# A change to a kernel

A Trainium2 kernel in raw Bass for eight cores. Each change is traced through the code before it is run; then its result is given, and at the end why.

## The inputs

From the reference program:

~~~python
kernel_name = 'mk_seq_postln_d1_jaxref_1024_a2efdd'
def setup_inputs(seed: int = 0):
    np.random.seed(seed)
    _w = jnp.asarray
    def _L0_attn_setup():
        import jax, jax.numpy as jnp
        import numpy as np
        B, T, D, H = (64, 512, 1024, 1024)
        key = jax.random.key(seed)
        k1, k2, k3 = jax.random.split(key, 3)
        scale = 0.02
        return {'x': jax.random.normal(k1, (B, T, D), dtype=jnp.float32), 'Wi': jax.random.normal(k2, (H, D), dtype=jnp.float32) * scale, 'bi': jnp.zeros((H,), dtype=jnp.float32), 'Wh': jax.random.normal(k3, (H, H), dtype=jnp.float32) * scale, 'bh': jnp.zeros((H,), dtype=jnp.float32)}
    _L0_attn_in = _L0_attn_setup()
    def _L0_ffn_setup():
        import jax, jax.numpy as jnp
        import numpy as np
        TOP_K = 4
        N_GROUP = 4
        TOPK_GROUP = 2
        ROUTED_SCALING = 1.0
        def _route(x_flat, gate_weight, e_bias):
            T = x_flat.shape[0]
            E = gate_weight.shape[0]
            logits = jnp.einsum('th,eh->te', x_flat, gate_weight)
            scores = jax.nn.sigmoid(logits)
            scores_for_choice = scores + e_bias[None, :]
            grp = scores_for_choice.reshape(T, N_GROUP, E // N_GROUP)
            top2, _ = jax.lax.top_k(grp, 2)
            group_scores = top2.sum(axis=-1)
            _, group_idx = jax.lax.top_k(group_scores, TOPK_GROUP)
            group_mask = jax.nn.one_hot(group_idx, N_GROUP, dtype=scores.dtype).sum(axis=1)
            score_mask = jnp.repeat(group_mask, E // N_GROUP, axis=1)
            tmp_scores = jnp.where(score_mask > 0, scores_for_choice, 0.0)
            _, topk_idx = jax.lax.top_k(tmp_scores, TOP_K)
            topk_weight = jnp.take_along_axis(scores, topk_idx, axis=1)
            denom = topk_weight.sum(axis=-1, keepdims=True) + 1e-20
            topk_weight = topk_weight / denom * ROUTED_SCALING
            return (topk_idx, topk_weight)
        key = jax.random.key(seed)
        k1, k2, k3, k4, k5 = jax.random.split(key, 5)
        B, S, H, I, E = (1, 2048, 1024, 512, 16)
        hidden_states = jax.random.normal(k1, (B, S, H), dtype=jnp.float32)
        gate_weight = jax.random.normal(k2, (E, H), dtype=jnp.float32) * (1.0 / np.sqrt(H))
        e_bias = jnp.zeros((E,), dtype=jnp.float32)
        gate_proj = jax.random.normal(k3, (E, I, H), dtype=jnp.float32) * 0.02
        up_proj = jax.random.normal(k4, (E, I, H), dtype=jnp.float32) * 0.02
        down_proj = jax.random.normal(k5, (E, H, I), dtype=jnp.float32) * 0.02
        return {'hidden_states': hidden_states, 'gate_weight': gate_weight, 'e_bias': e_bias, 'gate_proj': gate_proj, 'up_proj': up_proj, 'down_proj': down_proj}
    _L0_ffn_in = _L0_ffn_setup()
    _d = {
        "L0_attn_x": _L0_attn_in["x"],
        "L0_attn_Wi": _L0_attn_in["Wi"],
        "L0_attn_bi": _L0_attn_in["bi"],
        "L0_attn_Wh": _L0_attn_in["Wh"],
        "L0_attn_bh": _L0_attn_in["bh"],
        "L0_ffn_gate_weight": _L0_ffn_in["gate_weight"],
        "L0_ffn_e_bias": _L0_ffn_in["e_bias"],
        "L0_ffn_gate_proj": _L0_ffn_in["gate_proj"],
        "L0_ffn_up_proj": _L0_ffn_in["up_proj"],
        "L0_ffn_down_proj": _L0_ffn_in["down_proj"],
    }
    _x0 = _d["L0_attn_x"]
    _d["L0_attn_x"] = jax.random.normal(jax.random.fold_in(jax.random.key(seed), 1), (8, 2048, 1024), dtype=_x0.dtype)
    del _x0
    return _d
~~~

## The kernel

This version passes the check below. Parts that the changes do not touch are left out, as marked.

~~~python
import numpy as np
from contextlib import ExitStack
import concourse.bass as bass
import concourse.mybir as mybir
from concourse.bass_utils import run_bass_kernel_spmd
F32 = mybir.dt.float32
F16 = mybir.dt.float16
I32 = mybir.dt.int32
AF = mybir.ActivationFunctionType
OP = mybir.AluOpType
AX = mybir.AxisListType
D = 1024
T = 2048
NE = 16
II = 512
KC = D // 128
BIG = 65536.0
NT = 256
NTILE = T // NT
NSUB = T // 128
HR = 512
NP = 24
NS = 3
PSZ = 8192
FEAT = np.arange(D).reshape(4, 8, 32).transpose(1, 0, 2).reshape(D)
class Lane:
    def __init__(self, gen):
        self.gen = gen
        self.due = next(gen, None)
    def go(self, now):
        if self.due is None or self.due > now:
            return False
        self.due = next(self.gen, None)
        return True
def build_nc():
    nc = bass.Bass("TRN2", target_bir_lowering=False)
    x_fm = nc.dram_tensor("x_fm", [D, T], F32, kind="ExternalInput")
    wiT = nc.dram_tensor("wiT", [D, D], F32, kind="ExternalInput")
    whT = nc.dram_tensor("whT", [D, D], F32, kind="ExternalInput")
    b_in = nc.dram_tensor("b_in", [2, D], F32, kind="ExternalInput")
    gwT = nc.dram_tensor("gwT", [D, NE], F32, kind="ExternalInput")
    ebias = nc.dram_tensor("ebias", [1, NE], F32, kind="ExternalInput")
    moe_w = nc.dram_tensor("moe_w", [NP, 128, PSZ], F32, kind="ExternalInput")
    ident = nc.dram_tensor("ident", [128, 128], F16, kind="ExternalInput")
    invD_in = nc.dram_tensor("invD_in", [128, 128], F16, kind="ExternalInput")
    cidx_in = nc.dram_tensor("cidx_in", [128, 36], F32, kind="ExternalInput")
    w16 = nc.dram_tensor("w16", [NP, 128, PSZ], F16, kind="Internal")
    outT = nc.dram_tensor("outT", [D, T], F32, kind="ExternalOutput")
    es = ExitStack()
    with es:
        def sb(name, shape, dt):
            return es.enter_context(nc.sbuf_tensor(name, shape, dt))
        def psum(name):
            return es.enter_context(nc.psum_tensor(name, [128, 512], F32))
        def sem(name):
            return es.enter_context(nc.semaphore(name))
        id_sb = sb("id_sb", [128, 128], F16)
        invD_sb = sb("invD_sb", [128, 128], F16)
        cidx = sb("cidx", [128, 36], F32)
        eb_bc = sb("eb_bc", [128, NE], F32)
        gwT16 = sb("gwT16", [128, KC * NE], F16)
        bi_bc = sb("bi_bc", [128, 256], F32)
        warm = sb("warm", [128, 1], F32)
        wiT16 = sb("wiT16", [128, KC * D], F16)
        whT16 = sb("whT16", [128, KC * D], F16)
        x16 = [sb(f"x16_{i}", [128, KC * NT], F16) for i in range(2)]
        xi = [sb(f"xi{i}", [128, 256], F32) for i in range(2)]
        hist = sb("hist", [128, KC * HR], F16)
        h0 = sb("h0", [128, KC], F16)
        zt = [sb(f"zt{i}", [128, 128], F32) for i in range(2)]
        ru = [sb(f"ru{i}", [128, KC * NT], F32) for i in range(3)]
        u16 = [sb(f"u16_{i}", [128, KC * NT], F16) for i in range(2)]
        r16s = sb("r16s", [128, KC * 128], F16)
        r2s = sb("r2s", [128, KC * 128], F16)
        st_sb = sb("st_sb", [128, 256], F32)
        m2_sb = sb("m2_sb", [128, 128], F32)
        rs_sb = sb("rs_sb", [128, 128], F32)
        r16b = sb("r16b", [128, KC * NT], F16)
        r2b = sb("r2b", [128, KC * NT], F16)
        st2_sb = sb("st2_sb", [128, 512], F32)
        m22_sb = sb("m22_sb", [128, 256], F32)
# ... lines 82 to 84 left out
        R = [sb(f"rtR{i}", [128, 16], F32) for i in range(4)]
        G = [sb(f"rtG{i}", [128, 4], F32) for i in range(3)]
        H = [sb(f"rtH{i}", [128, 1], F32) for i in range(2)]
        comb16 = sb("comb16", [128, NE], F16)
        wbc = [sb(f"wbc{i}", [128, NE * NT], F16) for i in range(2)]
        s1 = [sb(f"s1_{i}", [128, NT], F32) for i in range(4)]
        s1w = [sb(f"s1w{i}", [128, NT], F32) for i in range(4)]
        act16 = sb("act16", [128, 64 * NT], F16)
        wsl = [sb(f"wsl{i}", [128, PSZ], F16) for i in range(NS)]
        zp = [psum(f"z{i}") for i in range(3)]
        xps = psum("xps")
        mps = psum("mps")
        pp = [psum(f"pp{i}") for i in range(3)]
        s_cst, s_wi, s_wh, s_gw, s_bias = sem("cst"), sem("wi"), sem("wh"), sem("gw"), sem("bias")
        s_x16 = [sem(f"x16l{i}") for i in range(2)]
        s_xl = [sem(f"xl{i}") for i in range(2)]
        s_cast = [sem(f"cast{i}") for i in range(NP)]
        s_wl = [sem(f"wl{i}") for i in range(NS)]
        s_h0, s_z, s_ta, s_tb, s_ha, s_hb = sem("h0r"), sem("z"), sem("ta"), sem("tb"), sem("ha"), sem("hb")
        s_xp, s_xi, s_xs, s_z0 = sem("xp"), sem("xi"), sem("xs"), sem("z0")
        s_m, s_mev = sem("m"), sem("mev")
        s_pr, s_r2 = sem("pr"), sem("r2")
        s_vc, s_rs, s_sub, s_un, s_u16, s_cb = sem("vc"), sem("rs"), sem("sub"), sem("un"), sem("u16r"), sem("cb")
        s_gu, s_sl, s_sw, s_act, s_dn, s_y = sem("gu"), sem("sl"), sem("sw"), sem("act"), sem("dn"), sem("y")
        s_p2, s_rs2, s_sub2, s_o, s_out = sem("p2"), sem("rs2"), sem("sub2"), sem("o"), sem("out")
        def cols(t, cc, n, lo, w, width):
            return bass.AP(t, cc * width + lo, [[t.shape[1], 128], [width, n], [1, w]])
        def rep(t, n, lo, w):
            return bass.AP(t, lo, [[t.shape[1], 128], [0, n], [1, w]])
        def h_chunk(t, b):
            if t == 0:
                return bass.AP(h0, b, [[KC, 128], [0, 32]])
            return bass.AP(hist, b * HR + (t - 1) % HR, [[KC * HR, 128], [0, 32]])
        unit_at, dn_at, st_at, lg_at, wb_at, ln2_at = {}, {}, {}, {}, {}, {}
        m_of = {}
        span = {}
        with nc.Block() as blk:
            @blk.tensor
            def _(te):
                def xi_mm(n, kc):
                    j = n // 8
                    for g in range(4):
                        mi = te.matmul(out=xps[32 * g:32 * g + 32, 0:256],
                                       lhsT=x16[j % 2][:, kc * NT + 32 * (n % 8): kc * NT + 32 * (n % 8) + 32],
                                       rhs=wiT16[:, kc * D + 256 * g: kc * D + 256 * (g + 1)],
                                       start=(kc == 0), stop=(kc == KC - 1),
                                       tile_position=(0, 32 * g), skip_group_check=True)
                        if kc == 0 and g == 0 and n > 0:
                            mi._wait_ge(s_xi, n)
                    if kc == KC - 1:
                        mi.then_inc(s_xp, 1)
                now = 0
                def moe():
                    for k in range(NTILE):
                        for q in range(64):
                            e, ic = divmod(q, 4)
                            n = NP * k + e
                            for half in range(2):
                                for kc in range(KC):
                                    yield (NT * (k + 1) + L_TILE if q == 0 and half == 0 and kc == 0 else 0)
                                    if half == 0 and kc == 0:
                                        if q == 0:
                                            te.wait_ge(s_u16, 4 * (k + 1))
                                        if ic == 0:
                                            te.wait_ge(s_wl[n % NS], 16 * (n // NS + 1))
                                    mi = te.matmul(out=pp[q % 3][:, NT * half:NT * (half + 1)],
                                                   lhsT=wsl[n % NS][:, 4096 * half + II * kc + 128 * ic:
                                                                    4096 * half + II * kc + 128 * (ic + 1)],
                                                   rhs=u16[k % 2][:, NT * kc:NT * (kc + 1)],
                                                   start=(kc == 0), stop=(kc == KC - 1), skip_group_check=True)
                                    if half == 0 and kc == 0:
                                        if q >= 3:
                                            mi._wait_ge(s_act, 64 * k + q - 2)
                                        elif k > 0:
                                            mi._wait_ge(s_y, 8 * (k - 1) + 6 + q)
                            mi.then_inc(s_gu, 1)
                            unit_at[k, q] = now
                        for h in range(KC):
                            n = NP * k + 16 + h
                            for i in range(64):
                                yield 0
                                if i == 0:
                                    te.wait_ge(s_wl[n % NS], 16 * (n // NS + 1))
                                mi = te.matmul(out=pp[(h + 1) % 3][:, 0:NT], lhsT=wsl[n % NS][:, 128 * i:128 * (i + 1)],
                                               rhs=act16[:, NT * i:NT * (i + 1)],
                                               start=(i == 0), stop=(i == 63), skip_group_check=True)
                                if h == 0 and i == 0:
                                    mi._wait_ge(s_act, 64 * k + 62)
                                elif h == 0 and i >= 62:
                                    mi._wait_ge(s_act, 64 * k + i + 1)
                                elif h >= 3 and i == 0:
                                    mi._wait_ge(s_y, 8 * k + h - 2)
                            mi.then_inc(s_dn, 1)
                            dn_at[k, h] = now
                def small():
                    m = 0
                    for k in range(NTILE):
                        for half in range(2):
                            j = 2 * k + half
                            s0 = 128 * (j + 1)
                            for kc in range(KC):
                                for src, lo in ((r16s, 0), (r2s, 128)):
                                    yield s0 + L_ST
                                    if kc == 0 and lo == 0:
                                        te.wait_ge(s_r2, j + 1)
                                    mi = te.matmul(out=mps[:, lo:lo + 128], lhsT=invD_sb[:, :],
                                                   rhs=src[:, 128 * kc:128 * (kc + 1)],
                                                   start=(kc == 0 and lo == 0), stop=(kc == KC - 1),
                                                   skip_group_check=True)
                                    if kc == 0 and lo == 0 and m > 0:
                                        mi._wait_ge(s_mev, m)
                            mi.then_inc(s_m, 1)
                            m_of["st", j] = m
                            m += 1
                            st_at[j] = now
                            for kc in range(KC):
                                yield s0 + L_LG
                                if kc == 0:
                                    te.wait_ge(s_u16, 2 * (j + 1))
                                mi = te.matmul(out=mps[:, 0:NE],
                                               lhsT=u16[k % 2][:, NT * kc + 128 * half: NT * kc + 128 * (half + 1)],
                                               rhs=gwT16[:, NE * kc:NE * (kc + 1)],
                                               start=(kc == 0), stop=(kc == KC - 1), skip_group_check=True)
                                if kc == 0:
                                    mi._wait_ge(s_mev, m)
                            mi.then_inc(s_m, 1)
                            m_of["lg", j] = m
                            m += 1
                            lg_at[j] = now
                            for w in range(4):
                                for i in range(4):
                                    yield s0 + L_WB + 2 * w
                                    if w == 0 and i == 0:
                                        te.wait_ge(s_cb, j + 1)
                                    mi = te.matmul(out=mps[:, 128 * i:128 * (i + 1)],
                                                   lhsT=bass.AP(comb16, 4 * w + i, [[NE, 128], [0, 128]]),
                                                   rhs=id_sb[:, :], start=True, stop=True, skip_group_check=True)
                                    if i == 0:
                                        mi._wait_ge(s_mev, m)
                                mi.then_inc(s_m, 1)
                                m_of["wb", j, w] = m
                                m += 1
                                wb_at[j, w] = now
                        if k > 0:
                            yield from ln2(k - 1, m, NT * (k + 1) + L_TILE + L_LN2)
                            m += 1
                    yield from ln2(NTILE - 1, m, 10 ** 6)
                def ln2(k, m, due):
                    for kc in range(KC):
                        for src, lo in ((r16b, 0), (r2b, NT)):
                            yield due
                            assert (k, KC - 1) in dn_at
                            if kc == 0 and lo == 0:
                                te.wait_ge(s_mev, m)
                            mi = te.matmul(out=mps[:, lo:lo + NT], lhsT=invD_sb[:, :],
                                           rhs=src[:, NT * kc:NT * (kc + 1)],
                                           start=(kc == 0 and lo == 0), stop=(kc == KC - 1), skip_group_check=True)
                            if lo == 0:
                                mi._wait_ge(s_p2, 8 * k + kc + 1)
                    mi.then_inc(s_m, 1)
                    m_of["st2", k] = m
                    ln2_at[k] = now
                te.wait_ge(s_cst, 16 * 12)
                te.wait_ge(s_wi, 16)
                for kc in range(KC):
                    if kc == 0:
                        te.wait_ge(s_x16[0], 16)
                    xi_mm(0, kc)
                te.wait_ge(s_wh, 16)
                te.wait_ge(s_gw, 16)
                te.wait_ge(s_h0, 1)
                for i in range(3):
                    for g in range(4):
                        mi = te.matmul(out=zp[i][32 * g:32 * g + 32, 0:256], lhsT=h_chunk(0, 0),
                                       rhs=whT16[:, 0:256], start=True, stop=False,
                                       tile_position=(0, 32 * g), skip_group_check=True)
# ... lines 261 to 263 left out
                while now < T or main.due is not None or side.due is not None:
                    if now < T:
                        t = now
                        for b in range(KC):
                            for g in range(4):
                                mi = te.matmul(out=zp[t % 3][32 * g:32 * g + 32, 0:256],
# ... lines 270 to 272 left out
                                               skip_group_check=True)
                                if t == 0 and b == 0 and g == 0:
                                    mi._wait_ge(s_xs, 1)
                                if t > 0 and b == 0 and g == 0:
                                    mi._wait_ge(s_ha, t)
                                if t > 0 and b == 4 and g == 0:
                                    mi._wait_ge(s_hb, t)
                        mi.then_inc(s_z, 1)
                        n = t // 32 + 1
                        if n < T // 32 and 8 <= t % 32 < 16:
                            if n % 8 == 0 and t % 32 == 8:
                                te.wait_ge(s_x16[(n // 8) % 2], 16 * (n // 16 + 1))
                            xi_mm(n, t % 32 - 8)
                    room += FILL if now < T else FILL_END
                    while room > 0:
                        if side.go(now):
                            room -= 0.5
                        elif main.go(now):
                            room -= 1.0
                        else:
                            room = 0.0
                    if main.due is None and side.due == 10 ** 6:
                        while side.due is not None:
                            side.go(10 ** 6)
                    now += 1
                span["steps"] = now
            @blk.scalar
            def _(sc):
                def silu():
                    for k in range(NTILE):
                        for q in range(64):
                            yield unit_at[k, q] + 1
                            sc.activation(out=s1[q % 4][:, :], in_=pp[q % 3][:, 0:NT],
                                          func=AF.Silu)._wait_ge(s_gu, 64 * k + q + 1).then_inc(s_sl, 1)
                def evac():
                    for k in range(NTILE):
                        for half in range(2):
                            j = 2 * k + half
                            yield st_at[j] + 1
                            sc.activation(out=st_sb[:, :], in_=mps[:, 0:256], func=AF.Copy
                                          )._wait_ge(s_m, m_of["st", j] + 1).then_inc(s_mev, 1)
                            for p in range(2):
                                yield lg_at[j] - 4 + 2 * p
                                sc.activation(out=cols(u16[k % 2], 4 * p, 4, 128 * half, 128, NT),
                                              in_=cols(ru[k % 3], 4 * p, 4, 128 * half, 128, NT),
                                              func=AF.Copy)._wait_ge(s_un, 2 * j + p + 1).then_inc(s_u16, 1)
                            yield lg_at[j] + 1
                            sc.activation(out=th_sb[:, :], in_=mps[:, 0:NE], func=AF.Tanh, scale=0.5
                                          )._wait_ge(s_m, m_of["lg", j] + 1).then_inc(s_mev, 1)
                            for w in range(4):
                                yield wb_at[j, w] + 1
                                sc.activation(out=cols(wbc[k % 2], 4 * w, 4, 128 * half, 128, NT),
                                              in_=mps[:, :].rearrange("p (e t) -> p e t", e=4),
                                              func=AF.Copy)._wait_ge(s_m, m_of["wb", j, w] + 1).then_inc(s_mev, 1)
                        if k > 0:
                            yield from evac2(k - 1)
                    yield from evac2(NTILE - 1)
                def evac2(k):
                    yield ln2_at[k] + 1
                    sc.activation(out=st2_sb[:, :], in_=mps[:, :], func=AF.Copy
                                  )._wait_ge(s_m, m_of["st2", k] + 1).then_inc(s_mev, 1)
                sc.activation(out=warm[:, :], in_=warm[:, :], func=AF.Silu)._wait_ge(s_h0, 1)
                main, side = Lane(silu()), Lane(evac())
                now = 0
                while now < T or main.due is not None or side.due is not None:
                    if now < T:
                        t = now
                        sc.activation(out=bass.AP(hist, t % HR, [[KC * HR, 128], [HR, 4]]),
                                      in_=bass.AP(zt[0], 0, [[128, 128], [32, 4]]),
                                      func=AF.Tanh)._wait_ge(s_ta, t + 1).then_inc(s_ha, 1)
                        sc.activation(out=bass.AP(hist, 4 * HR + t % HR, [[KC * HR, 128], [HR, 4]]),
                                      in_=bass.AP(zt[1], 0, [[128, 128], [32, 4]]),
                                      func=AF.Tanh)._wait_ge(s_tb, t + 1).then_inc(s_hb, 1)
                        main.go(now) or side.go(now)
                    else:
                        main.go(now)
                        side.go(now)
                    now += 1
            @blk.vector
            def _(v):
                vc = 0
                def xi_out():
                    for n in range(1, T // 32):
                        yield 32 * (n - 1) + 17
                        v.tensor_tensor(out=xi[n % 2][:, :], in0=xps[:, 0:256], in1=bi_bc[:, :],
                                        op=OP.add)._wait_ge(s_xp, n + 1).then_inc(s_xi, 1)
                def moe():
                    for k in range(NTILE):
                        for q in range(64):
                            yield unit_at[k, q] + 2
                            v.tensor_tensor(out=act16[:, NT * q:NT * (q + 1)], in0=pp[q % 3][:, NT:2 * NT],
                                            in1=s1w[q % 4][:, :], op=OP.mult
                                            )._wait_ge(s_sw, 64 * k + q + 1).then_inc(s_act, 1)
                        for h in range(KC):
                            yield dn_at[k, h] + 1
                            v.tensor_tensor(out=ru[k % 3][:, NT * h:NT * (h + 1)], in0=pp[(h + 1) % 3][:, 0:NT],
                                            in1=ru[k % 3][:, NT * h:NT * (h + 1)], op=OP.add
                                            )._wait_ge(s_dn, 8 * k + h + 1).then_inc(s_y, 1)
                def ln1():
                    for k in range(NTILE):
# ... lines 373 to 397 left out
                def tick():
                    nonlocal vc
                    vc += 1
                def rsqrt(var, y, w, s_last, per):
                    def done(i):
                        i._wait_ge(s_vc, vc).then_inc(s_vc, 1)
                        tick()
# ... lines 405 to 424 left out
                def route(j):
                    def done(i):
                        i._wait_ge(s_vc, vc).then_inc(s_vc, 1)
                        tick()
# ... lines 429 to 474 left out
                    ts(out=comb16[:, :], in0=R[2][:, :], scalar1=H[1][:, 0:1], scalar2=None,
                       op0=OP.mult)._wait_ge(s_vc, vc).then_inc(s_cb, 1)
                def ln2():
                    for k in range(NTILE):
                        yield ln2_at[k] + 2
                        v.tensor_tensor(out=m22_sb[:, :], in0=st2_sb[:, 0:NT], in1=st2_sb[:, 0:NT], op=OP.mult
                                        )._wait_ge(s_mev, m_of["st2", k] + 1).then_inc(s_vc, 1)
                        tick()
                        v.scalar_tensor_tensor(out=m22_sb[:, :], in0=st2_sb[:, NT:2 * NT], scalar=1e-5, in1=m22_sb[:, :],
                                               op0=OP.add, op1=OP.subtract
                                        )._wait_ge(s_vc, vc).then_inc(s_vc, 1)
                        tick()
                        yield from rsqrt(m22_sb, rs2_sb, st2_sb[:, NT:2 * NT], s_rs2, 2)
                        for p in range(4):
                            yield 0
                            a = cols(ru[k % 3], 2 * p, 2, 0, NT, NT)
                            v.tensor_tensor(out=a, in0=a, in1=rep(st2_sb, 2, 0, NT),
                                            op=OP.subtract).then_inc(s_sub2, 1)
                        for p in range(4):
                            yield 0
                            a = cols(ru[k % 3], 2 * p, 2, 0, NT, NT)
                            if p == 0:
                                v.wait_ge(s_rs2, k + 1)
                            v.tensor_tensor(out=a, in0=a, in1=rep(rs2_sb, 2, 0, NT),
                                            op=OP.mult)._wait_ge(s_sub2, 4 * k + p + 1).then_inc(s_o, 1)
                v.memset(warm[:], 0.0)
                v.memset(h0[:], 0.0).then_inc(s_h0, 1)
                v.wait_ge(s_cst, 16 * 12)
                v.tensor_tensor(out=bi_bc[:], in0=bi_bc[:, :], in1=rs2_sb[:, :], op=OP.add).then_inc(s_bias, 1)
                v.wait_ge(s_bias, 1)
                v.tensor_tensor(out=xi[0][:, :], in0=xps[:, 0:256], in1=bi_bc[:, :],
                                op=OP.add)._wait_ge(s_xp, 1).then_inc(s_xi, 1)
                def seed(t):
                    return v.stream_shuffle(out=zp[t % 3][:, 0:256], in_=xi[(t // 32) % 2][:, :], mask=[t % 32] * 32)
                v.wait_ge(s_z0, 1)
                seed(0)._wait_ge(s_xi, 1).then_inc(s_xs, 1)
                seed(1)
                xil, main, side, fin = Lane(xi_out()), Lane(moe()), Lane(ln1()), Lane(ln2())
                now = 0
                while now < T or main.due is not None or side.due is not None or fin.due is not None:
                    if now < T:
                        t = now
                        v.transpose(out=zt[0][:, :], in_=zp[t % 3][:, 0:128])._wait_ge(s_z, t + 1).then_inc(s_ta, 1)
                        v.transpose(out=zt[1][:, :], in_=zp[t % 3][:, 128:256]).then_inc(s_tb, 1)
                        if t + 2 < T:
                            seed(t + 2)
                        main.go(now) or xil.go(now) or side.go(now) or fin.go(now)
                    else:
                        main.go(now)
                        side.go(now)
                        fin.go(now)
                    now += 1
            @blk.gpsimd
            def _(gp):
                x_v = x_fm[:].rearrange("(c p) t -> p c t", p=128)
                def load_x16(j):
                    gp.dma_start(out=x16[j % 2][:].rearrange("p (c t) -> p c t", c=KC),
                                 in_=x_v[:, :, NT * j:NT * (j + 1)]).then_inc(s_x16[j % 2], 16)
                def load_x(j):
                    k, half = divmod(j, 2)
                    if k >= 3 and half == 0:
                        gp.wait_ge(s_out, 16 * (k - 2))
                    gp.dma_start(out=cols(ru[k % 3], 0, KC, 128 * half, 128, NT),
                                 in_=x_v[:, :, 128 * j:128 * (j + 1)]).then_inc(s_xl[j % 2], 16)
                def resid():
                    for j in range(NSUB):
                        k, half = divmod(j, 2)
                        a = cols(ru[k % 3], 0, KC, 128 * half, 128, NT)
                        yield 128 * (j + 1)
                        gp.wait_ge(s_xl[j % 2], 16 * (j // 2 + 1))
                        gp.wait_ge(s_ha, 128 * (j + 1))
                        gp.tensor_tensor(out=a, in0=a, in1=cols(hist, 0, KC, (128 * j) % HR, 128, HR),
                                         op=OP.add)._wait_ge(s_hb, 128 * (j + 1)).then_inc(s_pr, 1)
                        yield 0
                        gp.tensor_copy(out=r16s[:, :].rearrange("p (c t) -> p c t", c=KC), in_=a
                                       )._wait_ge(s_pr, j + 1)
                        yield 0
                        gp.tensor_tensor(out=r2s[:, :].rearrange("p (c t) -> p c t", c=KC), in0=a, in1=a,
                                         op=OP.mult).then_inc(s_r2, 1)
                        yield 0
                        if j + 1 < NSUB:
                            load_x(j + 1)
                        if half == 1 and k + 2 < NTILE:
                            gp.wait_ge(s_xp, 8 * k + 8)
                            load_x16(k + 2)
                def moe():
                    for k in range(NTILE):
                        for q in range(64):
                            e = q // 4
                            yield unit_at[k, q] + 1
                            gp.tensor_tensor(out=s1w[q % 4][:, :], in0=s1[q % 4][:, :],
                                             in1=wbc[k % 2][:, NT * e:NT * (e + 1)], op=OP.mult
                                             )._wait_ge(s_sl, 64 * k + q + 1).then_inc(s_sw, 1)
                        for h in range(KC):
                            yield dn_at[k, h] + 1
                            a = ru[k % 3][:, NT * h:NT * (h + 1)]
                            gp.tensor_copy(out=r16b[:, NT * h:NT * (h + 1)], in_=a)._wait_ge(s_y, 8 * k + h + 1)
                            gp.tensor_tensor(out=r2b[:, NT * h:NT * (h + 1)], in0=a, in1=a,
                                             op=OP.mult).then_inc(s_p2, 1)
                def casts():
                    for i in range(NP):
                        yield CAST_EVERY * i
                        if i > 0:
                            gp.wait_ge(s_ha, CAST_EVERY * i)
                        gp.dma_start(out=w16[i], in_=moe_w[i]).then_inc(s_cast[i], 16)
                load_x16(0)
                gp.dma_start(out=wiT16[:].rearrange("p (c n) -> p c n", c=KC),
                             in_=wiT[:].rearrange("(c p) n -> p c n", p=128)).then_inc(s_wi, 16)
                gp.dma_start(out=whT16[:].rearrange("p (c n) -> p c n", c=KC),
                             in_=whT[:].rearrange("(c p) n -> p c n", p=128)).then_inc(s_wh, 16)
                gp.dma_start(out=gwT16[:].rearrange("p (c n) -> p c n", c=KC),
                             in_=gwT[:].rearrange("(c p) n -> p c n", p=128)).then_inc(s_gw, 16)
                load_x(0)
                load_x16(1)
                main, side, fin = Lane(moe()), Lane(resid()), Lane(casts())
                now = 0
                while main.due is not None or side.due is not None or fin.due is not None:
                    main.go(now)
                    side.go(now)
                    fin.go(now)
                    now += 1
            @blk.sync
            def _(sync):
                out_v = outT[:].rearrange("(c p) t -> p c t", p=128)
                def store(k):
                    sync.wait_ge(s_o, 4 * (k + 1))
                    sync.dma_start(out=out_v[:, :, NT * k:NT * (k + 1)],
                                   in_=ru[k % 3][:].rearrange("p (c t) -> p c t", c=KC)).then_inc(s_out, 16)
                for dst, srcap in ((id_sb, ident), (invD_sb, invD_in), (cidx, cidx_in)):
                    sync.dma_start(out=dst[:], in_=srcap[:]).then_inc(s_cst, 16)
                sync.dma_start(out=eb_bc[:], in_=bass.AP(ebias, 0, [[0, 128], [1, NE]])).then_inc(s_cst, 16)
                for g in range(4):
                    for row, dst in ((0, bi_bc), (1, rs2_sb)):
                        sync.dma_start(out=dst[32 * g:32 * (g + 1), :],
                                       in_=bass.AP(b_in, row * D + 256 * g, [[0, 32], [1, 256]])
                                       ).then_inc(s_cst, 16)
                for n in range(NP * NTILE):
                    k, i = divmod(n, NP)
                    if k == 0:
                        sync.wait_ge(s_cast[i], 16)
                    if n >= NS:
                        k0, i0 = divmod(n - NS, NP)
                        if i0 < 16:
                            sync.wait_ge(s_gu, 64 * k0 + 4 * (i0 + 1))
                        else:
                            sync.wait_ge(s_dn, 8 * k0 + i0 - 15)
                    sync.dma_start(out=wsl[n % NS][:, :], in_=w16[i]).then_inc(s_wl[n % NS], 16)
                    if k > 0 and i == 12:
                        store(k - 1)
                store(NTILE - 1)
                sync.wait_ge(s_out, 16 * NTILE)
    return nc
L_ST = 8
L_LG = 36
L_WB = 62
L_TILE = 74
L_LN2 = 24
CAST_EVERY = 18
FILL = 6.25
FILL_END = 16.0
def _host_consts():
    p16 = np.arange(16)
    row = np.concatenate([p16 % 4 - BIG, np.arange(4) - BIG, p16 - BIG]).astype(np.float32)
    return dict(ident=np.eye(128, dtype=np.float16),
                invD_in=np.full((128, 128), 1.0 / D, np.float16),
                cidx_in=np.ascontiguousarray(np.tile(row, (128, 1))))
# ... lines 641 to 644 left out
    gp = np.asarray(L0_ffn_gate_proj, np.float32)[:, :, FEAT]
# ... lines 646 to 648 left out
    for half, w in ((0, gp), (1, up)):
# ... lines 650 to 676 left out
~~~

## The check

Each version is built for the chip and then run in the instruction-level simulator with its race detector on. The run must end, and the outputs must be finite and agree with the reference within bounds. A version can fail by a data race, a semaphore race, a deadlock, NaN or inf, wrong values, a read of memory that it has not written, or a refusal by the build. The simulator fills memory that was never written with NaN and refuses most reads of bytes that still belong to an earlier tile. The race detector takes semaphore waits and drains, with what follows from them, as order. Queue order serves between TensorE's matmuls and transposes, except in the row-tile case below; on another engine it does not order a compute instruction's write after an earlier compute instruction's read, whatever the distance. It also counts as data races, when nothing orders them, two engines on one PSUM bank and 32-partition quadrant, reads included; two matmuls from different row tiles of one tiling mode into one bank and quadrant; and two Pool instructions in which different Q7 cores both read or both write the same 16 partitions, the cores being counted from each operand's start partition. A wait on an engine's compute instruction covers its earlier compute instructions. Most reads of SBUF or PSUM bytes last written under another tensor's name are refused, padding included.

## Change 1, to the kernel above

~~~diff
--- before.py
+++ after.py
@@ -15,6 +15,7 @@
 II = 512
 KC = D // 128
 BIG = 65536.0
+NBLK = T // 32
 NT = 256
 NTILE = T // NT
 NSUB = T // 128
@@ -45,6 +46,7 @@
     invD_in = nc.dram_tensor("invD_in", [128, 128], F16, kind="ExternalInput")
     cidx_in = nc.dram_tensor("cidx_in", [128, 36], F32, kind="ExternalInput")
     w16 = nc.dram_tensor("w16", [NP, 128, PSZ], F16, kind="Internal")
+    xid = nc.dram_tensor("xid", [NBLK, 128, 256], F32, kind="Internal")
     outT = nc.dram_tensor("outT", [D, T], F32, kind="ExternalOutput")
     es = ExitStack()
     with es:
@@ -64,7 +66,8 @@
         wiT16 = sb("wiT16", [128, KC * D], F16)
         whT16 = sb("whT16", [128, KC * D], F16)
         x16 = [sb(f"x16_{i}", [128, KC * NT], F16) for i in range(2)]
-        xi = [sb(f"xi{i}", [128, 256], F32) for i in range(2)]
+        xi = [sb(f"xi{i}", [128, 256], F32) for i in range(3)]
+        xo = [sb(f"xo{i}", [128, 256], F32) for i in range(2)]
         hist = sb("hist", [128, KC * HR], F16)
         h0 = sb("h0", [128, KC], F16)
         zt = [sb(f"zt{i}", [128, 128], F32) for i in range(2)]
@@ -90,7 +93,7 @@
         s1 = [sb(f"s1_{i}", [128, NT], F32) for i in range(4)]
         s1w = [sb(f"s1w{i}", [128, NT], F32) for i in range(4)]
         act16 = sb("act16", [128, 64 * NT], F16)
-        wsl = [sb(f"wsl{i}", [128, PSZ], F16) for i in range(NS)]
+        wsl = [sb(f"wsl{i}", [128, PSZ], F16) for i in range(NS - 1)] + [wiT16]
         zp = [psum(f"z{i}") for i in range(3)]
         xps = psum("xps")
         mps = psum("mps")
@@ -102,6 +105,8 @@
         s_wl = [sem(f"wl{i}") for i in range(NS)]
         s_h0, s_z, s_ta, s_tb, s_ha, s_hb = sem("h0r"), sem("z"), sem("ta"), sem("tb"), sem("ha"), sem("hb")
         s_xp, s_xi, s_xs, s_z0 = sem("xp"), sem("xi"), sem("xs"), sem("z0")
+        s_xst = [sem(f"xst{i}") for i in range(2)]
+        s_xr = [sem(f"xr{i}") for i in range(3)]
         s_m, s_mev = sem("m"), sem("mev")
         s_pr, s_r2 = sem("pr"), sem("r2")
         s_vc, s_rs, s_sub, s_un, s_u16, s_cb = sem("vc"), sem("rs"), sem("sub"), sem("un"), sem("u16r"), sem("cb")
@@ -198,7 +203,7 @@
                             m += 1
                             st_at[j] = now
                             for kc in range(KC):
-                                yield s0 + L_LG
+                                yield st_at[j] + L_LG
                                 if kc == 0:
                                     te.wait_ge(s_u16, 2 * (j + 1))
                                 mi = te.matmul(out=mps[:, 0:NE],
@@ -213,7 +218,7 @@
                             lg_at[j] = now
                             for w in range(4):
                                 for i in range(4):
-                                    yield s0 + L_WB + 2 * w
+                                    yield lg_at[j] + L_WB + 2 * w
                                     if w == 0 and i == 0:
                                         te.wait_ge(s_cb, j + 1)
                                     mi = te.matmul(out=mps[:, 128 * i:128 * (i + 1)],
@@ -226,7 +231,9 @@
                                 m += 1
                                 wb_at[j, w] = now
                         if k > 0:
-                            yield from ln2(k - 1, m, NT * (k + 1) + L_TILE + L_LN2)
+                            while (k - 1, KC - 1) not in dn_at:
+                                yield now + 2
+                            yield from ln2(k - 1, m, dn_at[k - 1, KC - 1] + L_LN2)
                             m += 1
                     yield from ln2(NTILE - 1, m, 10 ** 6)
                 def ln2(k, m, due):
@@ -278,11 +285,12 @@
                                 if t > 0 and b == 4 and g == 0:
                                     mi._wait_ge(s_hb, t)
                         mi.then_inc(s_z, 1)
-                        n = t // 32 + 1
-                        if n < T // 32 and 8 <= t % 32 < 16:
-                            if n % 8 == 0 and t % 32 == 8:
+                        n = t // XI_STEPS + 1
+                        if n < NBLK:
+                            if n % 8 == 0 and t % XI_STEPS == 0:
                                 te.wait_ge(s_x16[(n // 8) % 2], 16 * (n // 16 + 1))
-                            xi_mm(n, t % 32 - 8)
+                            for kc in range(KC * (t % XI_STEPS) // XI_STEPS, KC * (t % XI_STEPS + 1) // XI_STEPS):
+                                xi_mm(n, kc)
                     room += FILL if now < T else FILL_END
                     while room > 0:
                         if side.go(now):
@@ -352,9 +360,11 @@
             def _(v):
                 vc = 0
                 def xi_out():
-                    for n in range(1, T // 32):
-                        yield 32 * (n - 1) + 17
-                        v.tensor_tensor(out=xi[n % 2][:, :], in0=xps[:, 0:256], in1=bi_bc[:, :],
+                    for n in range(1, NBLK):
+                        yield XI_STEPS * n
+                        if n > 2:
+                            v.wait_ge(s_xst[n % 2], 16 * ((n - 1) // 2))
+                        v.tensor_tensor(out=xo[n % 2][:, :], in0=xps[:, 0:256], in1=bi_bc[:, :],
                                         op=OP.add)._wait_ge(s_xp, n + 1).then_inc(s_xi, 1)
                 def moe():
                     for k in range(NTILE):
@@ -505,7 +515,10 @@
                 v.tensor_tensor(out=xi[0][:, :], in0=xps[:, 0:256], in1=bi_bc[:, :],
                                 op=OP.add)._wait_ge(s_xp, 1).then_inc(s_xi, 1)
                 def seed(t):
-                    return v.stream_shuffle(out=zp[t % 3][:, 0:256], in_=xi[(t // 32) % 2][:, :], mask=[t % 32] * 32)
+                    n = t // 32
+                    if t % 32 == 0 and n > 0:
+                        v.wait_ge(s_xr[n % 3], 16 * ((n + 2) // 3 if n % 3 else n // 3))
+                    return v.stream_shuffle(out=zp[t % 3][:, 0:256], in_=xi[n % 3][:, :], mask=[t % 32] * 32)
                 v.wait_ge(s_z0, 1)
                 seed(0)._wait_ge(s_xi, 1).then_inc(s_xs, 1)
                 seed(1)
@@ -518,7 +531,7 @@
                         v.transpose(out=zt[1][:, :], in_=zp[t % 3][:, 128:256]).then_inc(s_tb, 1)
                         if t + 2 < T:
                             seed(t + 2)
-                        main.go(now) or xil.go(now) or side.go(now) or fin.go(now)
+                        xil.go(now) or main.go(now) or side.go(now) or fin.go(now)
                     else:
                         main.go(now)
                         side.go(now)
@@ -554,9 +567,6 @@
                         yield 0
                         if j + 1 < NSUB:
                             load_x(j + 1)
-                        if half == 1 and k + 2 < NTILE:
-                            gp.wait_ge(s_xp, 8 * k + 8)
-                            load_x16(k + 2)
                 def moe():
                     for k in range(NTILE):
                         for q in range(64):
@@ -573,10 +583,18 @@
                                              op=OP.mult).then_inc(s_p2, 1)
                 def casts():
                     for i in range(NP):
-                        yield CAST_EVERY * i
-                        if i > 0:
-                            gp.wait_ge(s_ha, CAST_EVERY * i)
+                        yield CAST_FROM + CAST_EVERY * i
+                        gp.wait_ge(s_ha, CAST_FROM + CAST_EVERY * i)
                         gp.dma_start(out=w16[i], in_=moe_w[i]).then_inc(s_cast[i], 16)
+                def xloads():
+                    yield CAST_FROM
+                    gp.wait_ge(s_ha, CAST_FROM)
+                    load_x16(1)
+                    load_x(0)
+                    for j in range(2, T // 256):
+                        yield XI_STEPS * 8 * (j - 1) + 2
+                        gp.wait_ge(s_xp, 8 * (j - 1))
+                        load_x16(j)
                 load_x16(0)
                 gp.dma_start(out=wiT16[:].rearrange("p (c n) -> p c n", c=KC),
                              in_=wiT[:].rearrange("(c p) n -> p c n", p=128)).then_inc(s_wi, 16)
@@ -584,11 +602,10 @@
                              in_=whT[:].rearrange("(c p) n -> p c n", p=128)).then_inc(s_wh, 16)
                 gp.dma_start(out=gwT16[:].rearrange("p (c n) -> p c n", c=KC),
                              in_=gwT[:].rearrange("(c p) n -> p c n", p=128)).then_inc(s_gw, 16)
-                load_x(0)
-                load_x16(1)
-                main, side, fin = Lane(moe()), Lane(resid()), Lane(casts())
+                main, side, fin, xl = Lane(moe()), Lane(resid()), Lane(casts()), Lane(xloads())
                 now = 0
-                while main.due is not None or side.due is not None or fin.due is not None:
+                while main.due is not None or side.due is not None:
+                    xl.go(now)
                     main.go(now)
                     side.go(now)
                     fin.go(now)
@@ -608,29 +625,57 @@
                         sync.dma_start(out=dst[32 * g:32 * (g + 1), :],
                                        in_=bass.AP(b_in, row * D + 256 * g, [[0, 32], [1, 256]])
                                        ).then_inc(s_cst, 16)
-                for n in range(NP * NTILE):
-                    k, i = divmod(n, NP)
-                    if k == 0:
-                        sync.wait_ge(s_cast[i], 16)
-                    if n >= NS:
-                        k0, i0 = divmod(n - NS, NP)
-                        if i0 < 16:
-                            sync.wait_ge(s_gu, 64 * k0 + 4 * (i0 + 1))
+                def weights():
+                    for n in range(NP * NTILE):
+                        k, i = divmod(n, NP)
+                        if n >= NS:
+                            k0, i0 = divmod(n - NS, NP)
+                            yield unit_at[k0, 4 * i0 + 3] if i0 < 16 else dn_at[k0, i0 - 16]
+                            if i0 < 16:
+                                sync.wait_ge(s_gu, 64 * k0 + 4 * (i0 + 1))
+                            else:
+                                sync.wait_ge(s_dn, 8 * k0 + i0 - 15)
                         else:
-                            sync.wait_ge(s_dn, 8 * k0 + i0 - 15)
-                    sync.dma_start(out=wsl[n % NS][:, :], in_=w16[i]).then_inc(s_wl[n % NS], 16)
-                    if k > 0 and i == 12:
-                        store(k - 1)
+                            yield CAST_FROM + CAST_EVERY * i + 16
+                        if n == NS - 1:
+                            yield XI_STEPS * NBLK
+                            sync.wait_ge(s_xp, NBLK)
+                        if k == 0:
+                            sync.wait_ge(s_cast[i], 16)
+                        sync.dma_start(out=wsl[n % NS][:, :], in_=w16[i]).then_inc(s_wl[n % NS], 16)
+                        if k > 0 and i == 12:
+                            store(k - 1)
+                def xi_store():
+                    for n in range(1, NBLK):
+                        yield XI_STEPS * n + 1
+                        sync.wait_ge(s_xi, n + 1)
+                        sync.dma_start(out=xid[n], in_=xo[n % 2][:, :]).then_inc(s_xst[n % 2], 16)
+                def xi_load():
+                    for n in range(1, NBLK):
+                        yield max(32 * (n - 2), XI_STEPS * n + 3)
+                        if n > 2:
+                            sync.wait_ge(s_ha, 32 * (n - 2))
+                        sync.wait_ge(s_xst[n % 2], 16 * ((n + 1) // 2))
+                        sync.dma_start(out=xi[n % 3][:, :], in_=xid[n]).then_inc(s_xr[n % 3], 16)
+                wts, xst, xld = Lane(weights()), Lane(xi_store()), Lane(xi_load())
+                now = 0
+                while wts.due is not None:
+                    xst.go(now)
+                    xld.go(now)
+                    wts.go(now)
+                    now += 1
                 store(NTILE - 1)
                 sync.wait_ge(s_out, 16 * NTILE)
     return nc
 L_ST = 8
-L_LG = 36
-L_WB = 62
-L_TILE = 74
-L_LN2 = 24
-CAST_EVERY = 18
-FILL = 6.25
+L_LG = 27
+L_WB = 27
+L_TILE = 70
+L_LN2 = 14
+XI_STEPS = 4
+CAST_FROM = 4
+CAST_EVERY = 13
+FILL = 6.0
 FILL_END = 16.0
 def _host_consts():
     p16 = np.arange(16)
~~~

### Trace

1. The hunks in order.
- `NBLK` = 64, and a DRAM tensor `xid` [64,128,256] F32.
- `xi` grows to three buffers and `xo` adds two; `wsl[2]` becomes `wiT16`.
- New semaphores `s_xst[2]` and `s_xr[3]`.
- The `lg` and `wb` dues become relative to `st_at` and `lg_at`; `ln2` polls for `dn_at`.
- `xi_mm` runs a block every 4 steps, two `kc` per step.
- `xi_out` writes `xo`; `seed` waits `s_xr` and reads `xi[n % 3]`; `xil` goes first on Vector.
- Pool gets `xloads`, the x16 reload leaves `resid`, and the casts shift.
- Sync is rebuilt from three lanes, and the constants change.

2. Does `wsl[2]` = `wiT16` fit and stay ordered? `wiT16` is [128, 8*1024] F16 and `PSZ` is 8192, so shape and type match and the tensor name is the same. The net SBUF change is 16 KiB less and 3 KiB more. Its first slab, n=2, is issued after `sync.wait_ge(s_xp, NBLK)`. Blocks 0..63 each increment `s_xp` once, so 64 means that the last matmul reading `wiT16` has completed. The last block runs at t=248..251. PE first wants slab 2 at unit 8 of tile 0, after step 326. No later slab goes out before slab 2, but slab 3 is due only at `unit_at[0,3]`, also after 326. Closed.

3. `xps` and `x16`. At t=0..3, n=1 and kc runs 0-1, 2-3, 4-5, 6-7. At t=4, `xi_mm(2,0)` waits `s_xi` >= 2. Vector at now=4 issues `xi_out` 1 after the transposes of step 4, whose `s_z` is incremented before that PE wait. No cycle, and the write follows the read. For n=63, t=248..251 and Vector reads at 252.

4. `x16` reloads. `load_x16(1)` is issued after `s_ha` >= 4; PE waits for it at t=28 (n=8, `s_x16[1]` >= 16). `load_x16(2)` waits `s_xp` >= 8, meaning blocks 0..7 are done with slot 0; PE wants 32 at t=60 (n=16), while Pool issues at now=34. The last is j=7: `s_xp` >= 48, now=194, PE wants 64 at t=220; loads 1,3,5,7 make 64. Each reload follows a PE wait on the same semaphore, so increments do not mix. The removed wait in `resid` guarded only the moved load. `load_x(0)` is waited for at now=128. Pool's loop no longer checks `fin` or `xl`, but these end at 303 and 194, long before `main`.

5. `xo`. `xi_out` 3 writes `xo[1]` after `s_xst[1]` >= 16 (store 1); n=4 waits `s_xst[0]` >= 16 (store 2); n=63 waits 16*31, and stores 1,3..61 are 31. Stores wait `s_xi` >= n+1, which is `xi_out` n (block 0 gave 1). Store n+2 cannot be issued before store n was waited for, so no two are in flight on one semaphore.

6. `xid` and `xi`. Load n waits `s_xst[n % 2]` >= 16*((n+1)//2): 16, 16, 32, 32 for n=1..4, exactly store n. The Trainium skill's DMA page says that a full completion count, and not a shared queue, orders a dependent DMA; that count is waited for. Load 3 overwrites `xi[0]` after `s_ha` >= 32, which follows the transpose of step 31, queued on Vector behind the seeds of block 0. `seed` waits 16 for n=1,2,3, 32 for 4,5,6, and 16*21 for 63: the right ordinals for loads 1,4,.. / 2,5,.. / 3,6,... Each load into a slot follows the seed's wait for the former. The round trip keeps the layout [128,256] F32, so `mask` picks the same row.

7. Can Sync's single queue deadlock? Load n is issued at now=32(n-2) and wanted by the seed at step 32n-2. At now=20 and 33 it waits on casts 0 and 1, which need `s_ha` >= 4 and 17. Step 17 needs only `xi_out` up to 4, hence store 2, issued at now=9. At 256 the wait for `s_xp` 64 needs steps up to 251, whose stores are already issued. Later slabs are issued at the step where their old slot's last unit ended, some 21 to 24 steps before use. Load 63 is at 1952, and the `wts` loop lasts past 2118, so no lane is cut off.

8. Does the smaller `FILL` shift orders? A tile costs 1536 main plus about 48 side, 264 steps at 6.0, so tiles drift 8 steps each: ends near 589, 853, .., 1909 for tile 5. Gate weights for tile k come from `wb` of j=2k+1. With s0=256(k+1), `st` ends at s0+9, `lg` at s0+36, `wb` at s0+63..69, and the last `wbc` evacuation is at s0+70. The first unit ends no earlier than s0+72 and its Silu comes at s0+73, behind that evacuation on Scalar. Pool's wait on `s_sl` therefore covers it. It is a tight place, but it holds also at the tail: `wb` at 2110..2116, evacuation 2117, units from 2118.

9. PE could hang if it waits `s_u16` or `s_cb` at a step before the producer is issued. From `st_at` to `lg_at` is 27 steps, as formerly (9 to 36). From `lg_at` to `wb` is 27 against 26. Units now come every 2.67 steps instead of 2.56, so `main` takes Vector less often; `xil` takes one step in four only until 252, when no unit runs. The lines of `ln1` and `route` are partly left out.

10. `ln2` polling: `now` is read at resumption; the due is in the future, so the lane returns and the loop ends. The assertion holds because the key is tested. For k=1 it fires near 603. In the latest steady case, tile 5 ends near 1909, and `ln2` runs at about 1923..1925, before `st` of j=14 at 1928. The side sequence on Scalar keeps the same order as PE, so `m` counts still match.

11. Can `store(k-1)` block Sync until Vector needs a load? It comes at about 107 to 112 steps into tile k, whereas `ln2` starts 14 steps after tile k-1 ends. Vector has some 60 free slots in between, of which the next `ln1`/`route` takes perhaps half; `rsqrt` is partly hidden. Past that there is still a margin of over 20 steps before slab 13 is wanted. Tile 7's `load_x` wants store 4, issued near 1757, at 1795. It holds on this count.

12. Other reuse under drift. `u16` for tile k=7 is rewritten near 256k+160, when tile k-2's gate units ended near 256k+25; Scalar's earlier wait on `st` covers these PE reads. `wbc` is rewritten after PE has waited for `s_act` 64 in the down phase of tile k-2. After step 2048 tile 6 finishes at 16 per step; Vector then needs no `s_z`, and the acts are issued two steps after their units.

13. Weighing: no fault was found in the counts. The riskiest new access is the DMA of slab 2 over `wiT16`, closed by `sync.wait_ge(s_xp, NBLK)`; the remaining risk is a schedule hang in the partly hidden Vector lanes. The forecast is a pass.

Verdict before the run: it passes the check (chance of passing: 80 in 100).

### Result

The version deadlocked.

~~~text
DeadlockException: Deadlock detected!
simulate(): machine quiescent with 76 timeline(s) still parked — deadlock:
  core 0 I-74098: parked on SemWait { wait: SyncWait { sync_type: semaphore, id: 152, ant_name: Some("mev"), wait_mode: sem_ge_imm, wait_value: Some(90), wait_reg: None }, receive_overhead_ns: 29 }
  core 0 I-74115: pa
~~~

## Trying a fix

The printed line is a wait for `s_mev` >= 90. Tile 0 has 12 `mps` groups and each later tile 13, so number 90 is `evac2(5)`; PE awaits it in `st` of j=14, Vector in `ln2(5)`. Step 10 left out the polls: each `yield now + 2` resumption costs 0.5 `room`. Recounted, dn_at[5,7] is about 1916, so the new due is 1930 and ln2_at[5] about 1931. `s0 + L_ST`, 1928, is then past, and PE parks in that same step. `evac2(5)` is queued from 1932, behind the tanh of 1932, whose `s_z` PE cannot give. The changed due of `ln2` set it off. A repair must let the recurrence run until the evacuation is queued. Delaying `st` there holds under any drift. The `lg` and `wb` dues already leave 27 and 2 steps; `ln2(6)` comes after T.

~~~diff
--- before.py
+++ after.py
@@ -190,5 +190,5 @@
                             for kc in range(KC):
                                 for src, lo in ((r16s, 0), (r2s, 128)):
-                                    yield s0 + L_ST
+                                    yield max(s0 + L_ST, ln2_at.get(k - 2, -3) + 3)
                                     if kc == 0 and lo == 0:
                                         te.wait_ge(s_r2, j + 1)
~~~

`st` of j=14 now starts about step 1934, so the recurrence products of 1932 to 1934 precede its wait, and Scalar can queue `evac2(5)` even if a Silu takes one slot. Earlier tiles keep their dues. `lg`, `wb` and likely the left-out `ln1` follow `st_at`. The risks are an absolute due in `ln1` and a late `store(5)`, though its next slab is wanted only after T. A pass is more likely than not. Chance of passing: 77 in 100.

The patched version passed the check.

The run confirms the patch, not the recounted steps; no chip ran it. It cures the fault; `st` of j=14 gives up its fixed due, starting some six steps later. "each later tile 13" fails for tile 7, which has 14 with `ln2(7)`. "holds under any drift" covers only the `st` right after `ln2`: `ln2` ready right after the last `wb` could wait before its evacuation is queued, and wants a `wb_at` bound too. `ln1` was guessed.

## Why change 1 failed

The rule comes from the code: while the recurrence runs, PE may wait in order for an `mps` evacuation no earlier than the step at which Scalar can queue it, and only behind the recurrence products of that step. Scalar issues the evacuation after that step's tanh, which needs Vector's transposes and `s_z` from PE's own step.

In the kernel before the change fixed dues kept this distance: `ln2` was due at 256(k+1)+98 and the next `st` at 256(k+1)+136. Such mutual waits hang a chip too; the Trainium skill's hang page lists unsatisfiable waits.

The trace in hindsight. Step 10 went wrong: "tile 5 ends near 1909, and `ln2` runs at about 1923..1925, before `st` of j=14 at 1928." It asked the right question with a margin of three steps, but took the estimate from step 8, "1536 main plus about 48 side", which leaves out the polls.

Polling lasts from about 256(k+1)+70 to the end of tile k-1, which is longer for each later tile: some 8 steps for k=1 and over 50 for k=6, with a poll at every second step. Up to tile 5's end that is over 90 polls, some 46 units of `room`, between 7 and 8 steps: more than the margin.

"The side sequence on Scalar keeps the same order as PE" is true and makes the `m` counts match, but it does not show that the evacuation can be issued. Step 9 asked this about `s_u16` and `s_cb`, never about `s_mev`. The patched version ties the due of `st` to `ln2_at`, so that this margin no longer rests on the estimate.

To carry over. When a due time becomes relative to drifting work, recount the drift with every resumption that costs budget, polls included. Then check that the next fixed due still leaves the other engine a step to issue its evacuation before the in-order wait.
